# A change to a kernel

A Trainium2 kernel in raw Bass. Each change is traced through the code before it is run; then its result is given, and at the end why.

## The inputs

From the reference program:

~~~python
kernel_name = 'mk_cond_seq_d2_seqx_r2_f8fa6f'
~~~

The reference program's inputs, by name, type and shape:

~~~text
x: float32 [8, 512, 512]
itok_B_0_7: int32 [8]
condB_theta: float32 [8]
condB_phi: float32 [8]
L0_cond_Wi: float32 [8, 512, 2048]
L0_cond_bi: float32 [8, 2048]
L0_cond_Wo: float32 [8, 2048, 512]
L0_cond_bo: float32 [8, 512]
L0_cond_gamma: float32 [8, 512]
L0_cond_beta: float32 [8, 512]
~~~

## The kernel

This version passes the check below. Parts that the changes do not touch are left out, as marked.

~~~python
from contextlib import ExitStack
import numpy as np
import concourse.bass as bass
from concourse import mybir
F32 = mybir.dt.float32
F32R = mybir.dt.float32r
BF16 = mybir.dt.bfloat16
I32 = mybir.dt.int32
ALU = mybir.AluOpType
ACT = mybir.ActivationFunctionType
P = 128
LN_EPS = 1e-12
RING = 4
WARM_UPS = 11
LAG = 2
PAIRS = 7
def build(nc, xT, x_rows, experts, angles, weights, biases, params, out):
    BATCHES, _, KC, S = xT.shape
    E, TILES, _, TILE_W = weights.shape
    SB = x_rows.shape[2]
    H = x_rows.shape[3]
    WI = KC * P
    EARLY = TILES - LAG
    GROUPS = TILES // RING
    HALF = S // 2
    assert TILE_W == WI + H and GROUPS * RING == TILES and H == S == 512
    with ExitStack() as ctx:
        def sb(name, shape, dt):
            return ctx.enter_context(nc.sbuf_tensor(name, shape, dt))
        def sem(name):
            return ctx.enter_context(nc.semaphore(name))
        x_raw = sb("x_raw", [P, KC, S], F32)
        x_high = sb("x_high", [P, KC, S], F32R)
        x_low = sb("x_low", [P, KC, S], F32R)
        x_residual = sb("x_residual", [P, SB, H], F32)
        param = sb("param", [P, 2, H], F32)
        w_raw = sb("w_raw", [P, RING, TILE_W], F32)
# ... lines 38 to 79 left out
        h_bank = ctx.enter_context(nc.psum_tensor("h_bank", [P, RING, S], F32))
        row_bank = ctx.enter_context(nc.psum_tensor("row_bank", [P, SB, H], F32))
        w_landed = [sem(f"w_landed{i}") for i in range(RING)]
        x_landed = [sem(f"x_landed{k}") for k in range(KC)]
        residual_landed = sem("residual_landed")
        param_landed = sem("param_landed")
        wi_landed = [sem(f"wi_landed{k}") for k in range(KC)]
# ... lines 87 to 94 left out
        w_high_ready = sem("w_high_ready")
        w_split = sem("w_split")
        wi_high_ready = sem("wi_high_ready")
        wi_split = sem("wi_split")
# ... lines 99 to 117 left out
        h_split = sem("h_split")
        tile_used = sem("tile_used")
        rows_summed = sem("rows_summed")
        rows_taken = sem("rows_taken")
        residual_ready = sem("residual_ready")
# ... lines 123 to 139 left out
        def copy_of(b):
            return int(isinstance(b, int) and b == BATCHES - 1)
        out_order = ((0, 1), (2, 3), (), ())
        def is_first(n):
            return isinstance(n, int) and n == 0
        def flat(ap):
            return ap.rearrange("p a c -> p (a c)")
        def splits(b, t):
            if copy_of(b) and t == TILES - 2:
                return (flat(s_high[:]), flat(s_low[:])), (t_high[:, 2, :], t_low[:, 2, :])
            if copy_of(b) and t == TILES - 1:
                return (flat(t_high[:, 0:2, :]), flat(t_low[:, 0:2, :])), (t_high[:, 3, :], t_low[:, 3, :])
            j = t % RING
            return (w_high[:, j, :], w_low[:, j, :]), (h_high[:, j, :], h_low[:, j, :])
        UPPER, SIDE = 0, 2
        def lower(t):
            return 1 if t % 4 == 2 else 3
        def direct_tiles(b):
            return RING if is_first(b) else LAG
        def pair_tiles(b):
            return range(direct_tiles(b), TILES - RING * copy_of(b), 2)
        def nth(b, t):
            return (t - LAG) // 2 if is_first(b) else PAIRS * b + t // 2 - 1
        def in_pair(b, t):
            return t // 2 * 2 in pair_tiles(b)
        def sum_bank(b, t):
            if in_pair(b, t):
                return lower(t - 1) if t % 2 else UPPER
            if t < RING:
                return t if is_first(b) else (SIDE, 3)[t]
            return (3, SIDE, UPPER, 1)[t % RING]
        def used_part(b, t):
            return slice(WI // 2 if in_pair(b, t) and t % 2 else 0, TILE_W)
        def pairs(ap):
            return ap.rearrange("p (j two) -> p j two", two=2)
        block = ctx.enter_context(nc.Block())
        @block.sync
        def _(sp):
            def expert_of(b):
                return sp.value_load(expert[0:1, bass.ds(b, 1)], min_val=0, max_val=E - 1)
            def load_tile(e, t, slot):
                sp.dma_start(w_raw[:, slot, :], weights[e, t]).then_inc(w_landed[slot], 16)
            def store(b, s):
                sp.wait_ge(normalized, SB * b + s + 1)
                sp.dma_start(out[b, s], result[:, s, :]).then_inc(stored, 16)
            def load_batch(b, former, last=False):
                if is_first(b):
                    sp.wait_ge(expert_landed, 16)
                e = expert_of(b)
                for t in range(TILES - RING):
                    if t == (RING - 1 if is_first(b) else 1) and not last:
                        sp.wait_ge(x_split, KC * (b + 1))
                        sp.wait_ge(x_sums_step, 4 * (b + 1))
                        for k in range(KC):
                            sp.dma_start(x_raw[:, k, :], xT[b + 1][:, k, :]).then_inc(x_landed[k], 16)
                    if t == RING + 1:
                        if not is_first(b):
                            sp.wait_ge(rows_taken, SB * b)
                        sp.dma_start(x_residual[:], x_rows[b]).then_inc(residual_landed, 16)
                        if not is_first(b):
                            sp.wait_ge(tables_scaled, 2 * b)
                        sp.dma_start(param[:], params[bass.ds(e, 1), 0:2].to_broadcast([P, 2, H])) \
                            .then_inc(param_landed, 16)
                    sp.wait_ge(w_split, TILES * b + t + 1)
                    load_tile(e, t + RING, t % RING)
                    if former is not None and t in (7, 9):
                        store(former, (7, 9).index(t))
                if last:
                    store(former, SB - 2)
                    store(former, SB - 1)
                    return
                e_next = expert_of(b + 1)
                for slot in range(RING):
                    sp.wait_ge(w_split, TILES * (b + 1) - RING + slot + 1)
                    load_tile(e_next, slot, slot)
                    if former is not None and slot % 2:
                        store(former, SB - 2 + slot // 2)
            e_first = sp.value_load(experts[0:1, 0:1], min_val=0, max_val=E - 1)
            def load_chunk(k, first=0, count=RING, landed=None):
                cols = slice(k * P, (k + 1) * P)
                tiles = slice(first, first + count)
                sp.dma_start(w_raw[:, tiles, cols],
                             weights[e_first, tiles][:, :, cols].rearrange("t p c -> p t c")) \
                    .then_inc(wi_landed[k] if landed is None else landed, 16)
            def load_x(k):
                sp.dma_start(x_raw[:, k, :], xT[0][:, k, :]).then_inc(x_landed[k], 16)
            load_chunk(0, 0, 1, first_landed)
            load_chunk(0, 1, RING - 1)
            load_chunk(1)
            load_x(2)
            load_chunk(2)
            load_x(3)
            load_chunk(3)
            sp.dma_start(expert[:], experts).then_inc(expert_landed, 16)
            sp.dma_start(bias[:], biases).then_inc(bias_landed, 16)
            for t in range(RING):
                sp.dma_start(w_raw[:, t, WI:], weights[e_first, t][:, WI:]).then_inc(w_landed[t], 16)
            load_batch(0, None)
            with sp.Fori(1, BATCHES - 1) as b:
                load_batch(b, b - 1)
            load_batch(BATCHES - 1, BATCHES - 2, last=True)
            for s in range(SB):
                sp.wait_ge(normalized, SB * (BATCHES - 1) + s + 1)
                sp.dma_start(out[BATCHES - 1, s], result[:, s, :]).then_inc(last_stored, 16)
            sp.wait_ge(stored, 16 * SB * (BATCHES - 1))
            sp.wait_ge(last_stored, 16 * SB)
        @block.tensor
        def _(pe):
            def three_products(bank, stationary, moving, first, last):
                (s_high, s_low), (m_high, m_low) = stationary, moving
                pe.matmul(bank, s_high, m_high, start=first, stop=False)
                pe.matmul(bank, s_high, m_low, start=False, stop=False)
                return pe.matmul(bank, s_low, m_high, start=False, stop=last)
            def sum_hidden(b, t):
                (high, low), _ = splits(b, t)
                pe.wait_ge(w_split, TILES * b + t + 1)
                for k in range(KC):
                    if t == 0:
                        pe.wait_ge(x_split, KC * b + k + 1)
                    cols = slice(k * P, (k + 1) * P)
                    mm = three_products(h_bank[:, sum_bank(b, t), :], (high[:, cols], low[:, cols]),
                                        (x_high[:, k, :], x_low[:, k, :]), k == 0, k == KC - 1)
                mm.then_inc(hidden_summed, 1)
            def product(bank, weights_of, x_of, onto=True):
                out_half = h_bank[:, bank, 0:HALF]
                for k in range(KC // 2):
                    (w_hi, w_lo), (x_hi, x_lo) = weights_of(k), x_of(k)
                    pe.matmul(out_half, w_hi, x_hi, start=not onto and k == 0, stop=onto, skip_group_check=onto)
                    pe.matmul(out_half, w_hi, x_lo, start=False, stop=onto, skip_group_check=onto)
                    mm = pe.matmul(out_half, w_lo, x_hi, start=False, stop=onto or k == KC // 2 - 1,
                                   skip_group_check=onto)
                return mm
            def weights_in(b, t, half):
                (high, low), _ = splits(b, t)
                def of(k):
                    c = (half * (KC // 2) + k) * P
                    return high[:, c:c + P], low[:, c:c + P]
                return of
            def weights_summed(i):
                return lambda k: (s_high[:, i - 1, k * P:(k + 1) * P], s_low[:, i - 1, k * P:(k + 1) * P])
            def x_part(half, side):
                cols = slice(side * HALF, (side + 1) * HALF)
                return lambda k: (x_high[:, half * (KC // 2) + k, cols], x_low[:, half * (KC // 2) + k, cols])
            def x_summed(i):
                cols = lambda k: slice(k * HALF, (k + 1) * HALF)
                return lambda k: (t_high[:, i - 1, cols(k)], t_low[:, i - 1, cols(k)])
            def run(b, t):
                n = nth(b, t)
                pe.wait_ge(w_split, TILES * b + t + 1)
                pe.wait_ge(hidden_ready, TILES * b + t - 1)
                product(UPPER, weights_in(b, t, 0), x_part(0, 0), onto=False).then_inc(first_summed, 1)
                if is_first(b) and t == RING:
                    add_tile(b, t - LAG)
                if t == direct_tiles(b):
                    pe.wait_ge(t_split, 2 * b + 1)
                pe.wait_ge(s_split, n)
                product(SIDE, weights_summed(1), x_summed(1), onto=False).then_inc(fifth_summed, 1)
                if t - 2 in pair_tiles(b):
                    fourth_product(b, t - 2)
                pe.wait_ge(seeded, n)
                product(UPPER, weights_in(b, t, 1), x_part(1, 0)).then_inc(hidden_summed, 1)
                product(lower(t), weights_summed(2), x_summed(2)).then_inc(sixth_summed, 1)
                pe.wait_ge(fifth_copied, n)
                product(SIDE, weights_summed(4), x_part(1, 1)).then_inc(third_summed, 1)
                pe.wait_ge(partial_copied, n)
                if t == direct_tiles(b):
                    pe.wait_ge(t_split, 2 * b + 2)
                product(lower(t), weights_summed(3), x_summed(3)).then_inc(seventh_summed, 1)
            def fourth_product(b, t):
                pe.wait_ge(w_split, TILES * b + t + 2)
                pe.wait_ge(lower_right_ready, nth(b, t))
                product(lower(t), weights_in(b, t + 1, 1), x_summed(4)).then_inc(hidden_summed, 1)
            def rows_behind(b, t):
                if t == direct_tiles(b):
                    return (t - 1,) if is_first(b) else (0, 1, t)
                if is_first(b) and t == RING + 2:
                    return (t - 2, t - 1, t)
                return (t - 1, t)
            def first_group():
                cols = slice(0, P)
                pe.wait_ge(x_high_ready, 1)
                pe.wait_ge(wi_high_ready, 1)
                pe.matmul(h_bank[:, 0, :], w_high[:, 0, cols], x_high[:, 0, :], start=True, stop=False)
                pe.wait_ge(x_split, 1)
                pe.matmul(h_bank[:, 0, :], w_high[:, 0, cols], x_low[:, 0, :], start=False, stop=False)
                pe.wait_ge(wi_split, 1)
                pe.matmul(h_bank[:, 0, :], w_low[:, 0, cols], x_high[:, 0, :], start=False, stop=False)
                for k in range(KC // 2):
                    cols = slice(k * P, (k + 1) * P)
                    tiles = range(0 if k else 1, RING)
                    pe.wait_ge(x_split, k + 1)
                    pe.wait_ge(wi_high_ready, k + 2)
                    for t in tiles:
                        for moving in (x_high, x_low):
                            pe.matmul(h_bank[:, t, :], w_high[:, t, cols], moving[:, k, :],
                                      start=k == 0 and moving is x_high, stop=False)
                    pe.wait_ge(wi_split, k + 2)
                    for t in tiles:
                        pe.matmul(h_bank[:, t, :], w_low[:, t, cols], x_high[:, k, :], start=False, stop=False)
                def chunk(t, k):
                    cols = slice(k * P, (k + 1) * P)
                    return three_products(h_bank[:, t, :], (w_high[:, t, cols], w_low[:, t, cols]),
                                          (x_high[:, k, :], x_low[:, k, :]), False, k == KC - 1)
                k = KC // 2
                pe.wait_ge(x_split, k + 1)
                pe.wait_ge(wi_split, k + 2)
                for t in range(LAG):
                    chunk(t, k)
                pe.wait_ge(x_split, KC)
                pe.wait_ge(wi_split, KC + 1)
                for t in range(LAG):
                    chunk(t, KC - 1).then_inc(hidden_summed, 1)
                for t in range(LAG, RING):
                    chunk(t, k)
                    chunk(t, KC - 1).then_inc(hidden_summed, 1)
            def add_share(b, t, s, first, last):
                weights_of, hidden_of = splits(b, t)
                cols = slice(s * P, (s + 1) * P)
                return three_products(row_bank[:, s, :], tuple(h[:, cols] for h in hidden_of),
                                      tuple(w[:, WI:] for w in weights_of), first, last)
            def add_tile(b, t, first=False, shares=range(SB)):
                pe.wait_ge(h_split, TILES * b + t + 1)
                if is_first(b) and t < RING:
                    pe.wait_ge(w_split, t + 1)
                for s in shares:
                    if first and not is_first(b):
                        pe.wait_ge(rows_taken, SB * (b - 1) + s + 1)
                    mm = add_share(b, t, s, first, False)
                if s == SB - 1:
                    mm.then_inc(tile_used, 1)
            def close_rows(b, s, tiles):
                for t in tiles:
                    pe.wait_ge(h_split, TILES * b + t + 1)
                    mm = add_share(b, t, s, False, t == TILES - 1)
                if t == TILES - 1:
                    mm.then_inc(rows_summed, 1)
            def batch(b, last=False):
                if is_first(b):
                    first_group()
                    for t in range(LAG):
                        add_tile(b, t, first=(t == 0))
                else:
                    for t in range(LAG):
                        sum_hidden(b, t)
                for t in pair_tiles(b):
                    run(b, t)
                    if t + 2 in pair_tiles(b):
                        for ready in rows_behind(b, t):
                            add_tile(b, ready, first=(not is_first(b) and ready == 0))
                    else:
                        add_tile(b, t - 1, shares=range(SB // 2))
                        fourth_product(b, t)
                        add_tile(b, t - 1, shares=range(SB // 2, SB))
                for t in range(pair_tiles(b).stop, TILES):
                    if t % 2:
                        pe.wait_ge(hidden_ready, TILES * b + (TILES - RING if t == TILES - 1 else TILES - RING - 1))
                    sum_hidden(b, t)
                if not last:
                    close_rows(b, 0, (EARLY,))
                    for s in range(SB):
                        if s + 1 < SB:
                            close_rows(b, s + 1, (EARLY,))
                        close_rows(b, s, (TILES - 1,))
                else:
                    for s in range(SB):
                        for t in range(TILES - RING - LAG, TILES):
                            if s == 0:
                                pe.wait_ge(h_split, TILES * b + t + 1)
                            mm = add_share(b, t, s, False, t == TILES - 1)
                        mm.then_inc(rows_summed, 1)
            pe.wait_ge(zeros_ready, 1)
            for _ in range(WARM_UPS):
                pe.matmul(h_bank[:, RING - 1, :], zeros[:, :P], zeros[:], start=True, stop=True)
            batch(0)
            with pe.Fori(1, BATCHES - 1) as b:
                batch(b)
            batch(BATCHES - 1, last=True)
        @block.scalar
        def _(act):
            def high_x(b, chunks=range(KC)):
                for k in chunks:
                    act.wait_ge(x_landed[k], 16 * (b + 1))
                    act.copy(x_high[:, k, :], x_raw[:, k, :]).then_inc(x_high_ready, 1)
            def high_w(b, t):
                (high, _), _ = splits(b, t)
                act.wait_ge(w_landed[t % RING], 16 * (GROUPS * b + t // RING + 1))
                part = used_part(b, t)
                act.copy(high[:, part], w_raw[:, t % RING, part]).then_inc(w_high_ready, 1)
            def gelu(b, e, t):
                slot = t % RING
                if in_pair(b, t) and t % 2 == 0:
                    act.wait_ge(upper_right_ready, nth(b, t))
                act.wait_ge(hidden_summed, TILES * b + t + 1)
                act.activation(hidden[:, slot, :], h_bank[:, sum_bank(b, t), :], ACT.Gelu,
                               bias=bias[:, bass.ds(TILES * e + t, 1)]).then_inc(hidden_ready, 1)
            def high_h(b, t):
                _, (high, _) = splits(b, t)
                act.wait_ge(hidden_ready, TILES * b + t + 1)
                act.copy(high, hidden[:, t % RING, :]).then_inc(h_high_ready, 1)
            def activate(b, e, t):
                gelu(b, e, t)
                high_h(b, t)
            def seed_lower(b, t):
                act.wait_ge(first_summed, nth(b, t))
                act.copy(h_bank[:, lower(t), 0:HALF], h_bank[:, UPPER, 0:HALF]).then_inc(seeded, 1)
            def high_ahead(b, t):
                if t < RING:
                    if not is_first(b):
                        act.wait_ge(rows_summed, SB * b)
                else:
                    act.wait_ge(tile_used, EARLY * b + t - RING + 1)
                high_w(b, t)
            def high_s(b, t):
                act.wait_ge(w_sums_step, 4 * nth(b, t))
                if not (is_first(b) and t == RING):
                    act.wait_ge(seventh_summed, nth(b, t) - 1)
                act.copy(s_high[:], w_sums[:]).then_inc(s_high_ready, 1)
            def high_t(b, i):
                two = slice(2 * i, 2 * i + 2)
                act.wait_ge(x_sums_step, 4 * b + 2 * (i + 1))
                act.copy(t_high[:, two, :], x_sums[:, two, :]).then_inc(t_high_ready, 1)
            def square_rows(b, s):
                if s > 0:
                    act.wait_ge(squares_totalled, SB * b + s)
                act.activation(squares[:], rows[:, s, :], ACT.Square, bias=minus_mean[:, s:s + 1],
                               accum_out=square_total[:, s:s + 1]).then_inc(squares_totalled, 1)
            def pair(b, e, t, former, last):
                n = nth(b, t)
                if is_first(b) or t > LAG:
                    seed_lower(b, t)
                early = is_first(b) and t == RING
                if early:
                    high_ahead(b, t + 1)
                    high_ahead(b, t + LAG)
                act.wait_ge(fifth_summed, n)
                act.copy(fifth[:], h_bank[:, SIDE, 0:HALF]).then_inc(fifth_copied, 1)
                if t - 2 in pair_tiles(b):
                    activate(b, e, t - 1)
                act.wait_ge(sixth_summed, n)
                act.copy(partial[:], h_bank[:, lower(t), 0:HALF]).then_inc(partial_copied, 1)
                if not early:
                    high_ahead(b, t + 1)
                activate(b, e, t)
                if t + 2 in pair_tiles(b):
                    high_s(b, t + 2)
                if not early:
                    high_ahead(b, t + LAG)
                if former is not None and t in (LAG, RING):
                    if t == LAG:
                        act.wait_ge(mean_ready, b)
                    square_rows(former, t - LAG)
                    square_rows(former, t - 1)
                if not last and t == TILES - RING:
                    scale_tables(b, (cosines,))
                if t + 2 not in pair_tiles(b):
                    activate(b, e, t + 1)
                if not last and t == TILES - LAG:
                    scale_tables(b, (sines_,))
            def sines():
                act.wait_ge(angles_ready, 1)
                act.activation(sine[:], turned[:, 3, :], ACT.Sin)
                act.activation(cosine[:], to_cos[:], ACT.Sin).then_inc(trig_ready, 1)
            def scale_tables(b, factors):
                act.wait_ge(param_landed, 16 * (b + 1))
                if is_first(b):
                    act.wait_ge(trig_ready, 1)
                else:
                    act.wait_ge(scaled, SB * b)
                    act.wait_ge(tables_ready, b)
                def of_angle(ap, a):
                    return ap.rearrange("p g (j a two) -> p g j a two", a=2, two=2)[:, :, :, a, :]
                for to, factor in factors:
                    for a in range(2):
                        op = act.activation(of_angle(to[:], a), of_angle(param[:], a), ACT.Copy,
                                            scale=factor[:, bass.ds(2 * b + a, 1)])
                    op.then_inc(tables_scaled, 1)
            cosines, sines_ = (by_cosine, cosine), (by_sine, sine)
            def batch(b, former, last=False):
                e = act.value_load(expert[0:1, bass.ds(b, 1)], min_val=0, max_val=E - 1)
                for t in range(direct_tiles(b)):
                    if is_first(b):
                        for ahead in out_order[t]:
                            high_w_out(ahead)
                        if t == RING - 1:
                            high_s(b, RING)
                    elif t == 0:
                        high_ahead(b, LAG)
                    gelu(b, e, t)
                    if not is_first(b) and t == LAG - 1:
                        seed_lower(b, LAG)
                    high_h(b, t)
                    if is_first(b) and t == LAG:
                        high_ahead(b, RING)
                        high_t(b, 0)
                        high_t(b, 1)
                    if not is_first(b) and t == 0:
                        high_t(b, 1)
                for t in pair_tiles(b):
                    pair(b, e, t, former, last)
                if last:
                    t = TILES - RING
                    high_ahead(b, t + 1)
                    high_w(b, t + 2)
                    high_w(b, t + 3)
                    activate(b, e, t)
                    scale_tables(b, (cosines,))
                    activate(b, e, t + 1)
                    scale_tables(b, (sines_,))
                    activate(b, e, t + 2)
                    activate(b, e, t + 3)
                    return
                high_x(b + 1)
                high_ahead(b, TILES + 1)
                high_s(b + 1, LAG)
                high_t(b + 1, 0)
            def high_w_in(k, first=0, count=RING, landed=None):
                act.wait_ge(wi_landed[k] if landed is None else landed, 16)
                tiles, cols = slice(first, first + count), slice(k * P, (k + 1) * P)
                act.copy(w_high[:, tiles, cols], w_raw[:, tiles, cols]).then_inc(wi_high_ready, 1)
            def high_w_out(t):
                act.wait_ge(w_landed[t], 16)
                act.copy(w_high[:, t, WI:], w_raw[:, t, WI:]).then_inc(w_high_ready, 1)
# ... lines 562 to 578 left out
            with act.Fori(1, BATCHES - 1) as b:
                batch(b, b - 1)
            batch(BATCHES - 1, BATCHES - 2, last=True)
            for s in range(SB):
                act.wait_ge(last_mean_ready, s + 1)
                square_rows(BATCHES - 1, s)
        @block.vector
        def _(dve):
            def as_f32(ap):
                return ap.bitcast(F32)
            def low_x(b, chunks=range(KC)):
                for k in chunks:
                    dve.wait_ge(x_high_ready, KC * b + k + 1)
                    dve.tensor_tensor(x_low[:, k, :], x_raw[:, k, :], as_f32(x_high[:, k, :]),
                                      ALU.subtract).then_inc(x_split, 1)
            def low_w(b, t):
                (high, low), _ = splits(b, t)
                part = used_part(b, t)
                dve.wait_ge(w_high_ready, TILES * b + t + 1)
                dve.tensor_tensor(low[:, part], w_raw[:, t % RING, part], as_f32(high[:, part]),
                                  ALU.subtract).then_inc(w_split, 1)
            def low_h(b, t):
                _, (high, low) = splits(b, t)
                dve.wait_ge(h_high_ready, TILES * b + t + 1)
                dve.tensor_tensor(low, hidden[:, t % RING, :], as_f32(high), ALU.subtract).then_inc(h_split, 1)
            def sum_weights(b, t):
                done = 4 * (nth(b, t) - 1)
                if not (is_first(b) and t == RING):
                    dve.wait_ge(s_split, nth(b, t) - 1)
                for ahead in (t, t + 1):
# ... lines 609 to 618 left out
            def low_s(b, t):
                dve.wait_ge(s_high_ready, nth(b, t))
                dve.tensor_tensor(s_low[:], w_sums[:], as_f32(s_high[:]), ALU.subtract).then_inc(s_split, 1)
            def sum_x(b, steps=range(4)):
                def part(half, side):
                    return x_raw[:, half * (KC // 2):(half + 1) * (KC // 2), side * HALF:(side + 1) * HALF]
                b11, b12, b21, b22 = part(0, 0), part(0, 1), part(1, 0), part(1, 1)
                t1, t2, t3, t4 = (x_sums[:, i, :].rearrange("p (k c) -> p k c", k=KC // 2) for i in range(4))
                for step in steps:
                    to, left, right = ((t1, b12, b11), (t2, b22, t1), (t3, b22, b12), (t4, b21, t2))[step]
                    if not is_first(b):
                        dve.wait_ge(t_split, 2 * b)
                    if step == 0:
                        for k in range(KC):
                            dve.wait_ge(x_landed[k], 16 * (b + 1))
                    else:
                        dve.wait_ge(x_sums_step, 4 * b + step)
                    dve.tensor_tensor(to, left, right, ALU.subtract).then_inc(x_sums_step, 1)
            def low_t(b, i):
                two = slice(2 * i, 2 * i + 2)
                dve.wait_ge(t_high_ready, 2 * b + i + 1)
                dve.tensor_tensor(t_low[:, two, :], x_sums[:, two, :], as_f32(t_high[:, two, :]),
                                  ALU.subtract).then_inc(t_split, 1)
            def upper_right(b, t):
                dve.wait_ge(third_summed, nth(b, t))
                dve.wait_ge(partial_copied, nth(b, t))
                dve.tensor_tensor(h_bank[:, UPPER, HALF:S], h_bank[:, SIDE, 0:HALF], partial[:],
                                  ALU.add).then_inc(upper_right_ready, 1)
            def lower_right(b, t):
                dve.wait_ge(seventh_summed, nth(b, t))
                dve.wait_ge(fifth_copied, nth(b, t))
                dve.tensor_tensor(h_bank[:, lower(t), HALF:S], h_bank[:, lower(t), 0:HALF], fifth[:],
                                  ALU.add).then_inc(lower_right_ready, 1)
            def take_row(b, s):
                dve.wait_ge(rows_summed, SB * b + s + 1)
                dve.wait_ge(residual_ready, 16 * SB * (b + 1))
                dve.scalar_tensor_tensor(out=rows[:, s, :], in0=row_bank[:, s, :], scalar=1.0,
                                         in1=x_residual[:, s, :], op0=ALU.mult, op1=ALU.add,
                                         accum_out=row_total[:, s:s + 1]).then_inc(rows_taken, 1)
            def average(b, s, ready):
                dve.wait_ge(rows_taken, SB * b + s.stop)
                dve.tensor_scalar(minus_mean[:, s], row_total[:, s], -1.0 / H, None, ALU.mult) \
                    .then_inc(ready, 1)
            def scale_rows(b, s):
                if s > 0:
                    dve.wait_ge(normalized, SB * b + s)
                for to, gain in ((direct, by_cosine), (crossed, by_sine)):
                    op = dve.scalar_tensor_tensor(out=to[:], in0=rows[:, s, :], scalar=minus_mean[:, s:s + 1],
                                                  in1=gain[:, 0, :], op0=ALU.add, op1=ALU.mult)
                op.then_inc(scaled, 1)
            def rotate_rows(b, s):
                n = SB * b + s + 1
                dve.wait_ge(scaled, n)
                for i, sign in enumerate((ALU.add, ALU.subtract)):
                    op = dve.tensor_tensor(pairs(direct[:])[:, :, i], pairs(direct[:])[:, :, i],
                                           pairs(crossed[:])[:, :, 1 - i], sign)
                op.then_inc(rotated, 1)
                dve.wait_ge(rotated, n)
                dve.wait_ge(rstd_ready, n)
                dve.wait_ge(result_free, b + 1)
                dve.scalar_tensor_tensor(out=result[:, s, :], in0=direct[:], scalar=rstd[:, s:s + 1],
                                         in1=shift[:], op0=ALU.mult, op1=ALU.add).then_inc(normalized, 1)
            def make_shift(b):
                dve.wait_ge(tables_scaled, 2 * (b + 1))
                if not is_first(b):
                    dve.wait_ge(normalized, SB * b)
                for i, sign in enumerate((ALU.add, ALU.subtract)):
                    op = dve.tensor_tensor(pairs(shift[:])[:, :, i], pairs(by_cosine[:, 1, :])[:, :, i],
                                           pairs(by_sine[:, 1, :])[:, :, 1 - i], sign)
                op.then_inc(tables_ready, 1)
            def reduce_angles():
# ... lines 690 to 694 left out
                def in_turn(op):
                    nonlocal steps
                    steps += 1
                    op.then_inc(trig_step, 1)
                    dve.wait_ge(trig_step, steps)
# ... lines 700 to 712 left out
                dve.tensor_scalar(to_cos[:], to_cos[:], -1.0, float(np.pi / 2), ALU.mult, ALU.add) \
                    .then_inc(angles_ready, 1)
            def batch(b, former, last=False):
                rows_left = former is not None
                if is_first(b):
                    for t in range(RING):
                        for out_tile in out_order[t]:
# ... lines 720 to 729 left out
                    low_t(b, 1)
                else:
                    take_row(former, 0)
                    take_row(former, 1)
# ... lines 734 to 742 left out
                late = {2: ((scale_rows, 0),), 4: ((rotate_rows, 0), (scale_rows, 1)), 6: ((rotate_rows, 1),),
                        8: ((scale_rows, 2),), 10: ((rotate_rows, 2), (scale_rows, 3)), 12: ((rotate_rows, 3),)}
                ahead = {6: 0, 8: 1, 12: 2, 14: 3} if is_first(b) else {2: 0, 6: 1, 8: 2, 12: 3}
                if last:
                    late = {**late, 8: ((scale_rows, 2), (rotate_rows, 2)), 10: ()}
                for t in pair_tiles(b):
                    following = (b, t + 2) if t + 2 in pair_tiles(b) else None if last else (b + 1, LAG)
                    early, last_pair = is_first(b) and t == RING, t + 2 not in pair_tiles(b)
                    if early:
                        low_w(b, t + 1)
                    if following and t + 2 < TILES:
                        sum_weights(*following)
                    if t - 2 in pair_tiles(b):
                        low_h(b, t - 1)
                    upper_right(b, t)
                    if not last_pair:
                        lower_right(b, t)
                    if early:
                        low_w(b, t + LAG)
                    else:
                        low_w(b, t + 1)
                    if last_pair:
                        lower_right(b, t)
                    low_h(b, t)
                    if following and t + 2 < TILES:
                        low_s(*following)
                    if not early:
                        low_w(b, t + LAG)
                    if last_pair:
                        low_h(b, t + 1)
                    if rows_left and t in late:
                        for step, s in late[t]:
                            step(former, s)
                    if not last and t in ahead:
                        sum_x(b + 1, range(ahead[t], ahead[t] + 1))
                if last:
                    t = TILES - RING
                    low_w(b, t + 1)
# ... lines 781 to 792 left out
                make_shift(b)
                low_w(b, TILES + 1)
                low_s(b + 1, LAG)
                low_t(b + 1, 0)
            def low_w_in(k, nth, first=0, count=RING):
                dve.wait_ge(wi_high_ready, nth)
                tiles, cols = slice(first, first + count), slice(k * P, (k + 1) * P)
                dve.tensor_tensor(w_low[:, tiles, cols], w_raw[:, tiles, cols],
                                  as_f32(w_high[:, tiles, cols]), ALU.subtract).then_inc(wi_split, 1)
            def low_w_out(t):
                dve.wait_ge(w_high_ready, t + 1)
                dve.tensor_tensor(w_low[:, t, WI:], w_raw[:, t, WI:], as_f32(w_high[:, t, WI:]),
                                  ALU.subtract).then_inc(w_split, 1)
            dve.memset(zeros[:], 0.0).then_inc(zeros_ready, 1)
            reduce_angles()
            low_x(0, range(1))
            low_w_in(0, 1, 0, 1)
            low_w_in(0, 2, 1, RING - 1)
            for k in range(1, KC):
                low_x(0, range(k, k + 1))
                low_w_in(k, k + 2)
            batch(0, None)
            with dve.Fori(1, BATCHES - 1) as b:
                batch(b, b - 1)
            batch(BATCHES - 1, BATCHES - 2, last=True)
            b = BATCHES - 1
            dve.wait_ge(tables_ready, BATCHES)
            for s in range(SB):
                take_row(b, s)
                average(b, slice(s, s + 1), last_mean_ready)
                dve.wait_ge(last_mean_ready, s + 1)
                scale_rows(b, s)
                rotate_rows(b, s)
        @block.gpsimd
        def _(pool):
            def make_rstd(b, s):
                n = SB * b + s + 1
                pool.wait_ge(squares_totalled, n)
                pool.tensor_tensor(variance[:, s:s + 1], square_total[:, s:s + 1], one_of_row[:], ALU.mult) \
                    .then_inc(variance_ready, 1)
                pool.wait_ge(variance_ready, n)
                pool.tensor_tensor(var_eps[:, s:s + 1], variance[:, s:s + 1], epsilon[:], ALU.add).then_inc(eps_added, 1)
                pool.wait_ge(eps_added, n)
                pool.tensor_tensor(rstd[:, s:s + 1], var_eps[:, s:s + 1], minus_half[:], ALU.pow) \
                    .then_inc(rstd_ready, 1)
            def add_bias(b):
                e = pool.value_load(expert[0:1, bass.ds(b, 1)], min_val=0, max_val=E - 1)
                pool.wait_ge(residual_landed, 16 * (b + 1))
                for s in range(SB):
                    pool.dma_start(x_residual[:, s, :], params[bass.ds(e, 1), 2, :].to_broadcast([P, H]),
                                   accum_op=ALU.add).then_inc(residual_ready, 16)
            def batch(b, former):
                if former is not None:
                    for s in range(SB):
                        make_rstd(former, s)
                add_bias(b)
                if former is None:
                    pool.sem_inc(result_free, 1)
                else:
                    pool.wait_ge(stored, 16 * SB * (former + 1))
                    pool.sem_inc(result_free, 1)
            pool.memset(epsilon[:], LN_EPS)
            pool.memset(one_of_row[:], 1.0 / H)
            pool.memset(minus_half[:], -0.5).then_inc(constant_ready, 1)
            pool.wait_ge(expert_landed, 16)
            batch(0, None)
            with pool.Fori(1, BATCHES - 1) as b:
                batch(b, b - 1)
            batch(BATCHES - 1, BATCHES - 2)
            for s in range(SB):
                n = SB * (BATCHES - 1) + s + 1
                pool.wait_ge(squares_totalled, n)
                pool.tensor_scalar(var_eps[:, s:s + 1], square_total[:, s:s + 1], 1.0 / H, LN_EPS,
                                   ALU.mult, ALU.add).then_inc(eps_added, 1)
                pool.wait_ge(eps_added, n)
                pool.tensor_tensor(rstd[:, s:s + 1], var_eps[:, s:s + 1], minus_half[:], ALU.pow) \
                    .then_inc(rstd_ready, 1)
def kernel(x, itok_B_0_7, condB_theta, condB_phi, L0_cond_Wi, L0_cond_bi, L0_cond_Wo, L0_cond_bo,
           L0_cond_gamma, L0_cond_beta):
    import concourse.bacc as bacc
    from concourse.bass_utils import run_bass_kernel_spmd
    x, Wi, Wo = (np.asarray(a) for a in (x, L0_cond_Wi, L0_cond_Wo))
    B, S, H = x.shape
    E, _, I = Wi.shape
    KC, TILES, SB = H // P, I // P, S // P
    laid = {
        "xT": x.transpose(0, 2, 1).reshape(B, KC, P, S).transpose(0, 2, 1, 3),
        "x_rows": x.reshape(B, SB, P, H).transpose(0, 2, 1, 3),
        "experts": np.asarray(itok_B_0_7).reshape(1, B),
        "angles": np.stack([np.asarray(condB_theta), np.asarray(condB_phi)], 1).reshape(1, 2 * B),
        "weights": np.concatenate([
            Wi.reshape(E, KC, P, TILES, P).transpose(0, 3, 2, 1, 4).reshape(E, TILES, P, KC * P),
            Wo.reshape(E, TILES, P, H)], axis=3),
        "biases": np.asarray(L0_cond_bi).reshape(E * TILES, P).T,
        "params": np.stack([np.asarray(a) for a in (L0_cond_gamma, L0_cond_beta, L0_cond_bo)], 1),
    }
    nc = bacc.Bacc("TRN2", target_bir_lowering=False, num_devices=1)
    arrays, args = {}, []
    for name, a in laid.items():
        arrays[name + "_dram"] = a = np.ascontiguousarray(a)
        args.append(nc.dram_tensor(name + "_dram", a.shape, mybir.dt.from_np(a.dtype), kind="ExternalInput").ap())
    out = nc.dram_tensor("out_dram", (B, SB, P, H), F32, kind="ExternalOutput").ap()
# ... lines 895 to 898 left out
~~~

## The check

Each version is built for the chip and then run in the instruction-level simulator with its race detector on. The run must end, and the outputs must be finite and agree with the reference within bounds. A version can fail by a data race, a semaphore race, a deadlock, NaN or inf, wrong values, a read of memory that it has not written, or a refusal by the build. The simulator fills memory that was never written with NaN and refuses most reads of bytes that still belong to an earlier tile. The race detector takes semaphore waits and drains, with what follows from them, as order. Queue order serves between TensorE's matmuls and transposes, except in the row-tile case below; on another engine it does not order a compute instruction's write after an earlier compute instruction's read, whatever the distance. It also counts as data races, when nothing orders them, two engines on one PSUM bank and 32-partition quadrant, reads included; two matmuls from different row tiles of one tiling mode into one bank and quadrant; and two Pool instructions in which different Q7 cores both read or both write the same 16 partitions, the cores being counted from each operand's start partition. A wait on an engine's compute instruction covers its earlier compute instructions. Most reads of SBUF or PSUM bytes last written under another tensor's name are refused, padding included.

## Change 1, to the kernel above

~~~diff
--- before.py
+++ after.py
@@ -192,16 +192,18 @@
                         sp.wait_ge(x_sums_step, 4 * (b + 1))
                         for k in range(KC):
                             sp.dma_start(x_raw[:, k, :], xT[b + 1][:, k, :]).then_inc(x_landed[k], 16)
-                    if t == RING + 1:
-                        if not is_first(b):
+                    sp.wait_ge(w_split, TILES * b + t + 1)
+                    load_tile(e, t + RING, t % RING)
+                    if RING <= t < RING + SB:
+                        if not is_first(b) and t == RING:
                             sp.wait_ge(rows_taken, SB * b)
-                        sp.dma_start(x_residual[:], x_rows[b]).then_inc(residual_landed, 16)
+                        sp.dma_start(x_residual[:, t - RING, :], x_rows[b][:, t - RING, :]) \
+                            .then_inc(residual_landed, 16)
+                    if t == RING + SB:
                         if not is_first(b):
                             sp.wait_ge(tables_scaled, 2 * b)
                         sp.dma_start(param[:], params[bass.ds(e, 1), 0:2].to_broadcast([P, 2, H])) \
                             .then_inc(param_landed, 16)
-                    sp.wait_ge(w_split, TILES * b + t + 1)
-                    load_tile(e, t + RING, t % RING)
                     if former is not None and t in (7, 9):
                         store(former, (7, 9).index(t))
                 if last:
@@ -309,12 +311,6 @@
                 pe.wait_ge(w_split, TILES * b + t + 2)
                 pe.wait_ge(lower_right_ready, nth(b, t))
                 product(lower(t), weights_in(b, t + 1, 1), x_summed(4)).then_inc(hidden_summed, 1)
-            def rows_behind(b, t):
-                if t == direct_tiles(b):
-                    return (t - 1,) if is_first(b) else (0, 1, t)
-                if is_first(b) and t == RING + 2:
-                    return (t - 2, t - 1, t)
-                return (t - 1, t)
             def first_group():
                 cols = slice(0, P)
                 pe.wait_ge(x_high_ready, 1)
@@ -357,22 +353,20 @@
                 cols = slice(s * P, (s + 1) * P)
                 return three_products(row_bank[:, s, :], tuple(h[:, cols] for h in hidden_of),
                                       tuple(w[:, WI:] for w in weights_of), first, last)
-            def add_tile(b, t, first=False, shares=range(SB)):
+            def add_tile(b, t, first=False):
                 pe.wait_ge(h_split, TILES * b + t + 1)
                 if is_first(b) and t < RING:
                     pe.wait_ge(w_split, t + 1)
-                for s in shares:
+                for s in range(SB):
                     if first and not is_first(b):
                         pe.wait_ge(rows_taken, SB * (b - 1) + s + 1)
                     mm = add_share(b, t, s, first, False)
-                if s == SB - 1:
-                    mm.then_inc(tile_used, 1)
+                mm.then_inc(tile_used, 1)
             def close_rows(b, s, tiles):
                 for t in tiles:
                     pe.wait_ge(h_split, TILES * b + t + 1)
                     mm = add_share(b, t, s, False, t == TILES - 1)
-                if t == TILES - 1:
-                    mm.then_inc(rows_summed, 1)
+                mm.then_inc(rows_summed, 1)
             def batch(b, last=False):
                 if is_first(b):
                     first_group()
@@ -383,23 +377,18 @@
                         sum_hidden(b, t)
                 for t in pair_tiles(b):
                     run(b, t)
-                    if t + 2 in pair_tiles(b):
-                        for ready in rows_behind(b, t):
-                            add_tile(b, ready, first=(not is_first(b) and ready == 0))
-                    else:
-                        add_tile(b, t - 1, shares=range(SB // 2))
+                    if not (is_first(b) and t == RING):
+                        add_tile(b, t - LAG, first=(t == LAG))
+                    if t + 2 not in pair_tiles(b):
                         fourth_product(b, t)
-                        add_tile(b, t - 1, shares=range(SB // 2, SB))
+                    add_tile(b, t - 1)
                 for t in range(pair_tiles(b).stop, TILES):
                     if t % 2:
                         pe.wait_ge(hidden_ready, TILES * b + (TILES - RING if t == TILES - 1 else TILES - RING - 1))
                     sum_hidden(b, t)
                 if not last:
-                    close_rows(b, 0, (EARLY,))
                     for s in range(SB):
-                        if s + 1 < SB:
-                            close_rows(b, s + 1, (EARLY,))
-                        close_rows(b, s, (TILES - 1,))
+                        close_rows(b, s, range(EARLY, TILES))
                 else:
                     for s in range(SB):
                         for t in range(TILES - RING - LAG, TILES):
@@ -490,11 +479,9 @@
                     square_rows(former, t - LAG)
                     square_rows(former, t - 1)
                 if not last and t == TILES - RING:
-                    scale_tables(b, (cosines,))
+                    scale_tables(b, (cosines, sines_))
                 if t + 2 not in pair_tiles(b):
                     activate(b, e, t + 1)
-                if not last and t == TILES - LAG:
-                    scale_tables(b, (sines_,))
             def sines():
                 act.wait_ge(angles_ready, 1)
                 act.activation(sine[:], turned[:, 3, :], ACT.Sin)
@@ -837,7 +824,7 @@
                     .then_inc(rstd_ready, 1)
             def add_bias(b):
                 e = pool.value_load(expert[0:1, bass.ds(b, 1)], min_val=0, max_val=E - 1)
-                pool.wait_ge(residual_landed, 16 * (b + 1))
+                pool.wait_ge(residual_landed, 16 * SB * (b + 1))
                 for s in range(SB):
                     pool.dma_start(x_residual[:, s, :], params[bass.ds(e, 1), 2, :].to_broadcast([P, H]),
                                    accum_op=ALU.add).then_inc(residual_ready, 16)
~~~

### Trace

1. Hunks in diff order.
- SP `load_batch`: `load_tile` moves ahead; `x_residual` is loaded in four quarters at t=4..7, `param` at t=8. Touches `residual_landed`, `rows_taken`, `tables_scaled`, `param_landed`.
- PE: `rows_behind` is removed.
- PE `add_tile`: no `shares`; `tile_used` is raised on every call. `close_rows`: `rows_summed` is raised on every call.
- PE `batch`: after `run(b, t)` come tiles t-2 and t-1, with `fourth_product` between them in the last pair; rows close over `range(EARLY, TILES)`.
- ACT `pair`: both tables are scaled at t == TILES - RING.
- Pool `add_bias`: waits for `16 * SB * (b + 1)`.

2. Constants. `PAIRS = 7` with a middle `range(2, TILES, 2)` gives TILES=16, so EARLY=14, SB=4. Pairs are 4..14 in batch 0, 2..14 in a middle batch, 2..10 in the last.

3. Is every row tile added exactly once, in order? Batch 0: tiles 0 and 1 before the pairs; tile 2 inside `run(0, 4)`; t=4 skips t-2 and adds 3; t=6 adds 4, 5; t=14 adds 12, 13; closing adds 14, 15. Middle: t=2 adds 0, 1; t=8 adds 6, 7; t=14 adds 12, 13; then 14, 15. Last: t=10 adds 8, 9, and the closing loop starts at TILES-RING-LAG=10. `tile_used` rises 14 per non-last batch, which matches `EARLY * b`. `first=(t == LAG)` picks tile 0 only after batch 0; in batch 0 the pairs start at 4, and tile 0 already had `first`. The `rows_taken` wait for each share remains.

4. Even tiles are now added one pair later, so can ACT and PE wait on each other? `high_ahead(b, t + 1)` in pair t needs tile t-3 used. PE adds that after `run(t-2)`, as its t-1. `high_ahead(b, t + LAG)` needs tile t-2 used, which PE now adds after `run(t)`. What does `run(t)` need from ACT? `fifth_copied`, `partial_copied`, `seeded` and hidden tile t-2, all issued before that `high_ahead`. The add needs `h_split` of tile t-2, made by `low_h(b, t)` in DVE pair t-2. No cycle in a middle trip.

5. First trip: in batch 0, pair 4 waits for tile 2 early, and `if is_first(b) and t == RING: add_tile(b, t - LAG)` inside `run` still supplies it. Pair 6 needs tiles 3 and 4: tile 3 follows `run(4)`, tile 4 follows `run(6)`, with `low_h(0,4)` in DVE pair 4.

6. Last pair, t=14. ACT needs tile 11 for tile 15's weights (added after `run(12)`), then tile 12 for weights 16. PE adds 12 before `fourth_product(14)`, needing only `h_split` 13 of the batch. `fourth_product` needs `low_w(15)` and `lower_right`, which DVE issues before `low_h(14)` and `low_w(16)`. Tile 13 needs `low_h(13)`, early in DVE pair 14. `high_ahead(b, TILES + 1)` then finds count 14. In the last batch t=10 goes the same way with tiles 8, 9; the later `sum_hidden(12)` waits for `w_split`, whose chain ends at tile 8, already added.

7. Could the later adds let `h_high` or `w_high` be overwritten? `high_h(b, t)` reuses slot t%4 of tile t-4. In a middle batch, from tile 4 on, ACT passes `high_ahead(b, t)`, waiting on tile t-4's `tile_used`, before `activate(b, t)`: even t in pair t-2, odd t earlier in its own pair. Slots 2 and 3 at a batch start go through `rows_summed`. The DVE lows follow the high-ready semaphores.

8. Did the removed adds carry a PSUM order? `add_tile(b, t)` after `run(t)` had waited for `h_split` of tile t. `run(t+2)` still has `pe.wait_ge(hidden_ready, TILES * b + t - 1)`, here the gelu of tile t. That gelu follows `upper_right_ready`, so DVE has finished with UPPER and SIDE. The lower bank is written through `seeded`, and ACT's own `high_h` waits on `hidden_ready` before its later seed write. At a batch boundary `close_rows` waits for `h_split` 15 and 16 before the next `sum_hidden` takes SIDE and bank 3.

9. Closing: s=0 waits for 15 and 16, adds both, increments once; s=1..3 do likewise. `rows_summed` gains 4, and each increment sits on tile 15's matmul. Each row block is 512 fp32, one 2 KiB bank, so DVE reading bank s while PE closes s+1 uses different banks, the granularity the Trainium skill's PSUM page asks for.

10. SP. Loop t=0..11 covers 4..8, so all quarters and `param` are issued. Source and destination are both [128, 512]. `rows_taken >= SB * b` at t=4 precedes all four quarters on this queue, and `take_row` itself waits for all 64·b of `residual_ready`, so neither an old read nor an old accumulate remains. Where rows 2 and 3 are taken in `batch` is left out; the old code had the same wait one iteration later, so could the earlier load be the issue? It is later in fact: the old wait came at t=5 before `wait w_split` 6, the new one after tile 4's split and the load of tile 8, nearly the same point. Its count is unchanged, and tile 9's load, which now lies behind it, lay behind it before too.

11. Four DMAs share `residual_landed`. The Trainium skill's DMA page warns that a partial count says nothing about which transfer landed. The wait is 64(b+1), the complete total so far, and the next batch's increments come only after rows are taken, which follow `add_bias`. An intermediate value is never used.

12. `param` at t=8 waits for `tables_scaled` 2b, produced in the previous batch's ACT pair 12. In front of it now sits `store(former, 0)` at t=7, needing `rotate_rows(former, 0)` in DVE pair 4 and ACT squares in pair 2. None of these needs `param` of b. ACT pair 12 then needs `param_landed`, reachable since SP t=8 needs only `low_w(8)` from DVE pair 6 plus those.

13. Sines at t=12 instead of 14: is `by_sine` still being read? `scale_tables` waits for `scaled >= SB * b`, whose last increment comes from `scale_rows(former, 3)` in DVE pair 10, on the op reading `by_sine`; `tables_ready >= b` covers `make_shift`. Pair 10 of DVE needs nothing from ACT pair 12, so the wait ends. Count stays 2 per batch, and the last batch keeps its own two calls.

14. Forecast: no fault appears in the printed lines. The riskiest new access is the quartered residual load followed by the accumulating DMA, closed by `pool.wait_ge(residual_landed, 16 * SB * (b + 1))`; the delayed even-tile adds are closed by the h_split supply of the preceding pair. A pass is expected.

Verdict before the run: it passes the check (chance of passing: 92 in 100).

### Result

The version passed the check. It also gave the right result on a Trainium2 chip.

## Why change 1 passed

A near version failed with a semaphore race:

~~~text
SemaphoreRace: SP (I-167) increments semaphore 108:residual_landed from 16 to 32 and is not ordered after Pool (I-4857)'s wait for it >= 16, which can be met by SP (I-160) (incremented it to 16) and also by this update: on hardware the wait may pass after either.
~~~

From that version to this one:

~~~diff
--- before.py
+++ after.py
@@ -825,6 +825,6 @@
             def add_bias(b):
                 e = pool.value_load(expert[0:1, bass.ds(b, 1)], min_val=0, max_val=E - 1)
+                pool.wait_ge(residual_landed, 16 * SB * (b + 1))
                 for s in range(SB):
-                    pool.wait_ge(residual_landed, 16 * (SB * b + s + 1))
                     pool.dma_start(x_residual[:, s, :], params[bass.ds(e, 1), 2, :].to_broadcast([P, H]),
                                    accum_op=ALU.add).then_inc(residual_ready, 16)
~~~

The change splits one residual load into four quarter loads that all raise `residual_landed`, so the easiest break is a Pool wait on a partial count.

The near version waited inside the loop with `16 * (SB * b + s + 1)`. Its first wait, for 16, can be met by SP I-160, and SP I-167 raises the count from 16 to 32 with nothing ordering it after Pool I-4857's wait or after I-160's increment. These are likely the first two quarters of batch 0.

The rule comes from the message: a wait must not be open to different unordered increments. The DMA page of the Trainium skill gives the hardware reason: transfers finish on up to 16 engines independently, so with two in flight on one semaphore an intermediate value does not say which bytes landed.

This version waits once for `16 * SB * (b + 1)`, 64 per batch, which only all four quarters together can reach. The next batch cannot add to it early: SP first passes `sp.wait_ge(rows_taken, SB * b)`, `take_row` waits for `residual_ready`, and those increments come from the accumulating DMAs that Pool issues after its wait.

Before the change one load raised the count by 16 per batch, so `16 * (b + 1)` was already a full count. The near version on a chip: not run.

The trace in hindsight. The forecast was right. Step 11 decided it: a full total of 64(b+1), and next-batch increments held behind the rows taken. The near version's message confirms exactly that risk.

Step 10 is false where it says of the new wait "It is later in fact". The old `rows_taken` wait opened iteration 5, after tile 8's load and before the wait for `w_split` 6; the new one closes iteration 4, between the same two. Only quarters 1 to 3 and `param` move later.

Step 10 noted that the taking of rows 2 and 3 is left out; the pass settles that doubt for the simulator, and the chip run gave the right result. Tile accounting and waits in steps 3 to 6 recount correctly.

To carry over. When one DMA is split into several that raise the same semaphore, check that each wait asks for the total of everything in flight, and that later increments are ordered behind that wait or behind the increments it counts.
